# A change to a kernel

A Trainium2 kernel in raw Bass. Each change is traced through the code before it is run; then its result is given, and at the end why.

## The inputs

The reference program's inputs, by name, type and shape:

~~~text
x: float32 [6250, 128]
src: int32 [200000]
dst: int32 [200000]
edge_attr_64: float32 [200000, 64]
edge_type_8: int32 [200000]
edge_weight: float32 [200000]
L0_gnn_W: float32 [128, 128]
L0_gnn_b: float32 [128]
L1_gnn_node_proj_w: float32 [128, 128]
L1_gnn_node_proj_b: float32 [128]
L1_gnn_edge_W: float32 [2, 8, 128, 128]
L1_gnn_edge_b: float32 [2, 8, 128]
L1_gnn_gru_wih: float32 [2, 384, 128]
L1_gnn_gru_whh: float32 [2, 384, 128]
L1_gnn_gru_bih: float32 [2, 384]
L1_gnn_gru_bhh: float32 [2, 384]
L1_gnn_out_w: float32 [128, 128]
L1_gnn_out_b: float32 [128]
L2_gnn_W: float32 [8, 128, 16]
L2_gnn_a: float32 [8, 32, 1]
L2_gnn_ln_gamma: float32 [128]
L2_gnn_ln_beta: float32 [128]
L3_gnn_global_state: float32 [64]
L3_gnn_Wm1: float32 [128, 256]
L3_gnn_bm1: float32 [128]
L3_gnn_Wm2: float32 [128, 128]
L3_gnn_bm2: float32 [128]
L3_gnn_Wu1: float32 [128, 320]
L3_gnn_bu1: float32 [128]
L3_gnn_Wu2: float32 [128, 128]
L3_gnn_bu2: float32 [128]
L3_gnn_ln_g: float32 [128]
L3_gnn_ln_b: float32 [128]
~~~

## The kernel

This version passes the check below. Parts that the changes do not touch are left out, as marked.

~~~python
from contextlib import ExitStack
import concourse.bass as bass
from concourse import mybir
F32 = mybir.dt.float32
BF16 = mybir.dt.bfloat16
I32 = mybir.dt.int32
U32 = mybir.dt.uint32
ALU = mybir.AluOpType
ACT = mybir.ActivationFunctionType
AX = mybir.AxisListType.X
ds = bass.ds
P = 128
D = 128
N = 6250
E = 200000
NT = -(-N // P)
NPAD = NT * P
NLAST = N - (NT - 1) * P
TC = 7
NCH = NT // TC
CW = TC * P
GC = 14
GE = GC * P
NG = -(-E // GE)
PLAST = (E - (NG - 1) * GE) // GC
CLAST = (E - (NG - 1) * GE) % GC
SL = 4
T = 8
H = 8
HD = 16
# ... lines 31 to 33 left out
KCAP = -(-(NG * NT) // P) * P
# ... lines 35 to 41 left out
assert NT == NCH * TC and NG <= P and CLAST > 0
# ... lines 43 to 45 left out
class Chain:
    def __init__(self, eng, sem, per_turn=0, turn=0):
        self.eng, self.sem, self.n, self.base = eng, sem, 0, turn * per_turn
    def step(self, ins):
        ins.then_inc(self.sem, 1)
        self.n += 1
        self.eng.wait_ge(self.sem, self.base + self.n)
def passed(eng, tick):
    eng.sem_inc(tick, 1)
def over(ap, n):
    return ap.unsqueeze(2).to_broadcast([ap.shape[0], ap.shape[1], n])
def rows(ap, n):
    return ap.unsqueeze(1).to_broadcast([ap.shape[0], n, ap.shape[1]])
def build(nc, x, src, dst, edge_attr_64, edge_type_8, edge_weight, L0_gnn_W, L0_gnn_b, L1_gnn_node_proj_w,
# ... lines 60 to 63 left out
    V = nc.vector
# ... lines 65 to 76 left out
    def sb(ctx, name, shape, dt=F32):
        return ctx.enter_context(nc.sbuf_tensor(name, shape, dt))
    def ps(ctx, name, shape):
        return ctx.enter_context(nc.psum_tensor(name, shape, F32))
    in_stage = []
    def sems(prefix, names):
        made = [nc.alloc_semaphore(name=f"{prefix}_{n}") for n in names.split()]
        in_stage.extend(made)
        return made
# ... lines 86 to 89 left out
    with ExitStack() as whole:
# ... lines 91 to 95 left out
        iota_row = sb(whole, "iota_row", [P, P])
# ... lines 97 to 107 left out
        deg = sb(whole, "deg", [P, 2, NT])
        dinv = sb(whole, "dinv", [P, NT])
        cntinv = sb(whole, "cntinv", [P, NT])
        has = sb(whole, "has", [P, NT])
        turns_to = sb(whole, "turns_to", [1, 2 * (NCH + 1)], I32)
        S = sb(whole, "S", [P, NT, 2 * H])
        den = sb(whole, "den", [P, NT, H])
        sj_ends = sb(whole, "sj_ends", [P, 2 * H])
        real = sb(whole, "real", [P, NT])
# ... lines 117 to 120 left out
        wgt = sb(early, "wgt", [P, NG * GC])
# ... lines 122 to 124 left out
        with ExitStack() as ctx:
# ... lines 126 to 138 left out
            wps = ps(ctx, "wps", [P, 2, 512])
            sps = ps(ctx, "sps", [P, 512])
            fill, x_in, edges_in, w_in, small_in, iotas, wtp, wtc, mini, minis, made, chain, rowed = sems(
                "setup", "fill x_in edges_in w_in small_in iotas wtp wtc mini minis made chain rowed")
            with nc.Block() as block:
# ... lines 144 to 168 left out
                def _(sp):
                    sp.wait_ge(fill, 6)
                    body = E // GE * GE
                    for tile, array in ((dstI, dst), (srcI, src), (typI, edge_type_8), (wgt, edge_weight)):
# ... lines 173 to 194 left out
                    with nc.allow_non_contiguous_dma("a few columns of biases"):
                        for col, n, ap in col_loads:
                            sp.dma_start(bcol[:, col:col + n], ap).then_inc(small_in, 16)
                        for t in range(2):
                            for h in range(H):
                                sp.dma_start(acol[h * HD:(h + 1) * HD, t:t + 1],
                                             L2_gnn_a[h, t * HD:(t + 1) * HD, :]).then_inc(small_in, 16)
                    sp.wait_ge(edges_in, 12 * 16)
                    for table, tile in ((dst_d, dstI), (src_d, srcI), (row_d, rowI)):
                        if tile is rowI:
# ... lines 205 to 210 left out
                def _(pool):
                    pool.iota(iota_row[:], [[1, P]], base=0, channel_multiplier=0,
                              allow_small_or_imprecise_dtypes=True).then_inc(iotas, 1)
                    pool.iota(iota_colI[:], [[0, 1]], base=0, channel_multiplier=1).then_inc(iotas, 1)
                    pool.iota(h8[:], [[-HD, H]], base=0, channel_multiplier=1,
                              allow_small_or_imprecise_dtypes=True).then_inc(iotas, 1)
# ... lines 217 to 220 left out
                    pool.memset(wgt[:, (NG - 1) * GC:], 0.0).then_inc(fill, 1)
# ... lines 222 to 250 left out
                def _(dve):
                    own = Chain(dve, chain)
                    dve.wait_ge(iotas, 3)
                    own.step(V.tensor_copy(iota_col[:], iota_colI[:]))
                    own.step(V.memset(ones[:], 1.0))
                    V.tensor_tensor(out=ident[:], in0=iota_row[:], in1=iota_col[:].to_broadcast([P, P]),
                                    op=ALU.is_equal).then_inc(made, 1)
# ... lines 258 to 261 left out
                    own.step(V.tensor_scalar(h8[:], h8[:], float(HD), None, ALU.is_lt))
# ... lines 263 to 288 left out
        def norm(dve, own, r, sq, st, var_ready, rooted, turn, n, k):
# ... lines 290 to 292 left out
            own.step(V.tensor_tensor(out=r3, in0=r3, in1=over(st[:, 0:TC], D), op=ALU.subtract))
# ... lines 294 to 298 left out
            own.step(V.tensor_tensor(out=r3, in0=r3, in1=over(st[:, TC:2 * TC], D), op=ALU.mult))
        NORM_STEPS = 7
# ... lines 301 to 307 left out
        with ExitStack() as ctx:
# ... lines 309 to 322 left out
            before = sb(ctx, "before", [P, 3, NCH, KT])
# ... lines 324 to 326 left out
            tps = ps(ctx, "tps", [P, 2, P])
            cps = ps(ctx, "cps", [P, 8])
            lps = ps(ctx, "lps", [P, P])
            ips = ps(ctx, "ips", [P, KT, 4])
            iotas, mins, turned, nwin, cums, sels, itp, table, stored, chain, lastm, lastt, tcol, trow = sems(
                "items", "iotas mins turned nwin cums sels itp table stored chain lastm lastt tcol trow")
# ... lines 333 to 335 left out
            xp = ps(ctx, "xp", [P, CW])
            hp = ps(ctx, "hp", [P, CW])
            staged, xturned, xcopied, product, taken, split = sems("h", "staged xturned xcopied product taken split")
            with nc.Block() as block:
                @block.gpsimd
                def _(pool):
                    pool.iota(kk[:], [[1, KCAP]], base=0, channel_multiplier=0,
                              allow_small_or_imprecise_dtypes=True).then_inc(iotas, 1)
                    pool.iota(kcol[:], [[P, KT]], base=0, channel_multiplier=1,
                              allow_small_or_imprecise_dtypes=True).then_inc(iotas, 1)
                    pool.iota(kf[:], [[SL, KCAP // SL + 1]], base=0, channel_multiplier=0,
                              allow_small_or_imprecise_dtypes=True).then_inc(iotas, 1)
                    own = Chain(pool, split)
                    own.step(nc.gpsimd.memset(w4[:], 1.0))
                    own.step(nc.gpsimd.tensor_copy(w4[:, :, 0], wgt[:]))
                    own.step(nc.gpsimd.tensor_tensor(out=wr, in0=wgt[:], in1=w4[:, :, 0], op=ALU.subtract))
                    own.step(nc.gpsimd.tensor_copy(w4[:, :, 1], wr))
                    own.step(nc.gpsimd.tensor_tensor(out=wr, in0=wr, in1=w4[:, :, 1], op=ALU.subtract))
                    own.step(nc.gpsimd.tensor_copy(w4[:, :, 2], wr))
                @block.scalar
                def _(act):
                    for c in range(2):
                        act.copy(xs[:, c], X[:, c * CW:(c + 1) * CW]).then_inc(staged, 1)
                    for c in range(NCH):
# ... lines 360 to 363 left out
                        act.wait_ge(product, c + 1)
                        act.copy(HB[:, c * CW:(c + 1) * CW], hp[:]).then_inc(taken, 1)
                @block.vector
                def _(dve):
                    own = Chain(dve, chain)
# ... lines 369 to 378 left out
                    own.step(V.tensor_tensor(out=nwI[0:NG], in0=gm[0:NG, 1:2], in1=gm[0:NG, 0:1], op=ALU.subtract))
                    own.step(V.tensor_single_scalar(nwI[0:NG], nwI[0:NG], 7, op=ALU.arith_shift_right))
                    own.step(V.tensor_scalar(gm[0:NG, 2:3], nwI[0:NG], 1.0, None, ALU.add))
                    own.step(V.tensor_tensor(out=upto[:], in0=iota_row[:], in1=iota_col[:].to_broadcast([P, P]), op=ALU.is_ge))
# ... lines 383 to 385 left out
                    own.step(V.tensor_tensor(out=gm[0:NG, 4:5], in0=gm[0:NG, 3:4], in1=gm[0:NG, 2:3], op=ALU.subtract))
# ... lines 387 to 390 left out
                    dve.wait_ge(iotas, 3)
# ... lines 392 to 424 left out
                def _(pe):
                    def x_times_w(c0, c1):
                        for c in range(c0, c1):
# ... lines 428 to 434 left out
                            times(pe, hp, xT[:, c % 2], w0[:]).then_inc(product, 1)
# ... lines 436 to 458 left out
        with ExitStack() as ctx:
# ... lines 460 to 467 left out
            dps = [ps(ctx, f"dps{b}", [4, P]) for b in range(2)]
            tps = ps(ctx, "deg_tps", [P, NT, 4])
            item_ready = sems("deg", " ".join(f"item_ready{s}" for s in range(SL)))
            taken, placed, hot, product, done, chain, zeroed, turned, dsq, rooted, final, scaled, stored, late = sems(
                "deg", "taken placed hot product done chain zeroed turned dsq rooted final scaled stored late")
            with nc.Block() as block:
                @block.sync
                def _(sp):
                    n = sp.value_load(turns_to[0:1, NCH:NCH + 1], min_val=1, max_val=KCAP // SL)
                    sp.wait_ge(zeroed, 1)
                    with sp.Fori(0, n) as i:
                        for s in range(SL):
                            k = i * SL + s
                            sp.wait_ge(done, k + 1)
                            sp.dma_start(itm[:, s, :], items_d[ds(k, 1), :].to_broadcast([P, 4])
                                         ).then_inc(item_ready[s], 16)
# ... lines 484 to 489 left out
                def _(dve):
                    own = Chain(dve, chain)
# ... lines 492 to 494 left out
                    own.step(V.tensor_copy(iota_gc[:], over(iota_row[:], GC)))
                    dve.sem_inc(done, SL - 1)
                    def add_item(k, s):
                        col = dve.value_load(itm[0:1, s, 1:2], min_val=0, max_val=N - 1)
                        dve.wait_ge(product, k + 1)
                        dve.wait_ge(done, k + SL - 1)
                        passed(dve, tick)
                        V.tensor_tensor(out=acc[0:4, ds(col, P)], in0=acc[0:4, ds(col, P)], in1=dps[s % 2][:],
                                        op=ALU.add).then_inc(done, 1)
                    n = dve.value_load(turns_to[0:1, NCH:NCH + 1], min_val=1, max_val=KCAP // SL)
                    with dve.Fori(0, n) as i:
                        for s in range(SL):
                            k = i * SL + s
                            dve.wait_ge(placed, k + 1)
                            V.tensor_tensor(out=OH[:, s % 2], in0=rows(at[:, s], P), in1=iota_gc[:],
                                            op=ALU.is_equal).then_inc(hot, 1)
                            add_item(k, (s - 1) % SL)
                    add_item(n * SL, SL - 1)
                    dve.wait_ge(done, n * SL + SL)
# ... lines 514 to 525 left out
                    for c in range(NCH):
                        hb = tiles3(HB[:, c * CW:(c + 1) * CW])
                        V.tensor_tensor(out=hb, in0=hb, in1=over(dinv[:, c * TC:(c + 1) * TC], D),
# ... lines 529 to 533 left out
                def _(pool):
                    n = pool.value_load(turns_to[0:1, NCH:NCH + 1], min_val=1, max_val=KCAP // SL)
                    with pool.Fori(0, n) as i:
                        for s in range(SL):
                            pool.wait_ge(item_ready[s], i * 16 + 16)
                            passed(pool, tick)
                            g = pool.value_load(itm[0:1, s, 2:3], min_val=0, max_val=NG - 1)
                            nc.gpsimd.tensor_copy(wg[:, s], w4[:, ds(g * GC, GC), :])
                            nc.gpsimd.tensor_copy(dg[:, s], dstI[:, ds(g * GC, GC)]).then_inc(taken, 1)
                            pool.wait_ge(taken, i * SL + s + 1)
                            passed(pool, tick)
                            nc.gpsimd.tensor_scalar(at[:, s], dg[:, s], itm[:, s, 0:1], None,
                                                    ALU.subtract).then_inc(placed, 1)
# ... lines 547 to 551 left out
                def _(pe):
                    pe.wait_ge(zeroed, 1)
                    pe.matmul(dps[(SL - 1) % 2][:], zero[:, 0:4], zero[:], start=True, stop=True).then_inc(product, 1)
                    n = pe.value_load(turns_to[0:1, NCH:NCH + 1], min_val=1, max_val=KCAP // SL)
                    with pe.Fori(0, n) as i:
                        for s in range(SL):
                            k = i * SL + s
                            pe.wait_ge(hot, k + 1)
                            pe.wait_ge(done, k + SL - 1)
# ... lines 561 to 563 left out
                            mm.then_inc(product, 1)
                    pe.wait_ge(final, 1)
                    for t in range(NT):
                        mm = pe.transpose(tps[:, t, :], acc[0:4, t * P:(t + 1) * P], ident[0:4, 0:4])
                    mm.then_inc(turned, 1)
        parts.close()
        def turns(eng, to, c, body):
            t0 = eng.value_load(to[0:1, ds(c, 1)], min_val=0, max_val=KCAP // SL)
            t1 = eng.value_load(to[0:1, ds(c + 1, 1)], min_val=0, max_val=KCAP // SL)
            with eng.If(t0 < t1):
                with eng.Fori(t0, t1) as i:
                    body(i)
        def aggregate(name, table, index, stage, weighted=False, ex=None, attr=False, sl=SL):
            to = turns_to[:, (sl // SL - 1) * (NCH + 1):(sl // SL) * (NCH + 1)]
            with ExitStack() as ctx:
                ctx.callback(end_stage)
                G = sb(ctx, f"{name}_G", [P, sl, GC, D])
                OH = sb(ctx, f"{name}_OH", [P, 2, GC, P])
                idx = sb(ctx, f"{name}_idx", [P, sl, GC], I32)
# ... lines 583 to 588 stand in the diff
                gathered = sems(name, " ".join(f"gathered{s}" for s in range(sl)))
                idx_ready = sems(name, " ".join(f"idx_ready{s}" for s in range(sl)))
                item_ready, added, product, oh_ready, chain, rows_ready, acc_ready, done = sems(
                    name, "item_ready added product oh_ready chain rows_ready acc_ready done")
                if attr:
                    at_ = sb(ctx, f"{name}_at", [P, sl, GC, ED])
                    atT = sb(ctx, f"{name}_atT", [P, GC // 2, P])
                    tp = PS[:, 0:2].rearrange("p a n -> p (a n)")[:, 0:GC // 2 * P].rearrange("p (q n) -> p q n", n=P)
                    ep = [PS[:, 2 + 2 * a:4 + 2 * a].rearrange("p a n -> p (a n)")[:, 0:GC // 2 * P].rearrange(
                        "p (q n) -> p q n", n=P) for a in range(2)]
                    attr_in = sems(name, " ".join(f"attr_in{s}" for s in range(sl)))
                    turned, copied, ep_ready, summed, at_zeroed = sems(
                        name, "at_turned at_copied ep_ready summed at_zeroed")
                    full = (NG - 1) * GE
                    at_rows = edge_attr_64[0:full, :].rearrange("(g p c) f -> g p (c f)", p=P, c=GC)
                    at_last = edge_attr_64[full:full + PLAST * GC, :].rearrange("(p c) f -> p (c f)", c=GC)
                    at_rest = edge_attr_64[full + PLAST * GC:E, :].rearrange("(p c) f -> p (c f)", c=CLAST)
                run = stage(ctx, name, PS, buf, st, acc_ready, done)
                with nc.Block() as block:
                    @block.sync
                    def _(sp):
                        n = sp.value_load(to[0:1, NCH:NCH + 1], min_val=1, max_val=KCAP // sl)
                        with sp.Fori(0, n) as i:
                            for s in range(sl):
                                k = i * sl + s
                                sp.wait_ge(added, k + 1)
                                sp.dma_start(itm[:, s, :], items_d[ds(k, 1), :].to_broadcast([P, 4])
                                             ).then_inc(item_ready, 16)
                                sp.wait_ge(item_ready, k * 16 + 16)
                                passed(sp, tick)
                                g = sp.value_load(itm[0:1, s, 2:3], min_val=0, max_val=NG - 1)
                                sp.dma_start(idx[:, s, :], index[ds(g, 1), :].rearrange("a (p c) -> (a p) c", c=GC)
                                             ).then_inc(idx_ready[s], 16)
                                if attr:
                                    sp.wait_ge(at_zeroed, 1)
                                    with sp.If(g < NG - 1):
                                        g = sp.value_load(itm[0:1, s, 2:3], min_val=0, max_val=NG - 2)
                                        sp.dma_start(at_[:, s].rearrange("p c f -> p (c f)"),
                                                     at_rows[ds(g, 1)].rearrange("a p f -> (a p) f")).then_inc(attr_in[s], 32)
# ... lines 628 to 633 left out
                    def _(act):
                        def items(i):
# ... lines 636 to 640 left out
                            for s in range(sl):
                                act.wait_ge(summed, i * sl + s + 1)
                                act.activation(G[:, s], G[:, s], ACT.Relu).then_inc(rows_ready, 1)
# ... lines 644 to 646 left out
                        with act.Fori(0, NCH) as c:
                            if attr:
                                turns(act, to, c, items)
                            run.scalar(act, c)
                    @block.gpsimd
                    def _(pool):
                        n = pool.value_load(to[0:1, NCH:NCH + 1], min_val=1, max_val=KCAP // sl)
                        with pool.Fori(0, n) as i:
                            for s in range(sl):
                                pool.wait_ge(idx_ready[s], i * 16 + 16)
                                passed(pool, tick)
                                for c in range(GC):
                                    pool.indirect_dma_start(
                                        G[:, s, c, :], None, table,
                                        bass.IndirectOffsetOnAxis(ap=idx[:, s, c:c + 1].bitcast(U32), axis=0)
                                    ).then_inc(gathered[s], 16)
                    @block.vector
                    def _(dve):
                        dve.sem_inc(added, sl)
# ... lines 666 to 676 stand in the diff
                                passed(dve, tick)
# ... lines 678 to 695 stand in the diff
                                    dve.wait_ge(ep_ready, i * sl + s + 1)
                                    for a in range(2):
                                        ga = G[:, s].rearrange("p (q a) f -> p q a f", a=2)[:, :, a, :]
                                        last = V.tensor_tensor(out=ga, in0=ga, in1=ep[a], op=ALU.add)
                                    last.then_inc(summed, 1)
                            one_hot(0)
                            own_part(0)
                            for s in range(sl):
                                k = i * sl + s
                                if s + 1 < sl:
                                    one_hot(s + 1)
                                    own_part(s + 1)
                                col = dve.value_load(itm[0:1, s, 1:2], min_val=0, max_val=N - 1)
                                dve.wait_ge(product, k + 1)
# ... lines 710 to 715 stand in the diff
                            dve.wait_ge(added, t1 * sl + sl)
                            dve.sem_inc(acc_ready, 1)
                            run.vector(dve, c)
                            dve.wait_ge(done, c + 1)
                    @block.tensor
                    def _(pe):
                        def items(i):
                            def attr_turn(s):
                                pe.wait_ge(attr_in[s], i * 32 + 32)
                                for c in range(GC // 2):
                                    mm = pe.transpose(tp[:, c, :], at_[:, s, 2 * c:2 * c + 2].rearrange("p a f -> p (a f)"),
                                                      ident[:])
                                mm.then_inc(turned, 1)
                            def attr_product(s):
                                pe.wait_ge(copied, i * sl + s + 1)
                                for c in range(GC):
                                    h = c % 2 * ED
                                    mm = pe.matmul(ep[c % 2][:, c // 2, :], atT[h:h + ED, c // 2, :],
                                                   W(W_M1E)[h:h + ED, :], start=True, stop=True)
                                mm.then_inc(ep_ready, 1)
                            if attr:
# ... lines 737 to 739 left out
                            for s in range(sl):
                                k = i * sl + s
                                if attr and s + 1 < sl:
# ... lines 743 to 747 left out
                                pe.wait_ge(oh_ready, k + 1)
                                if ex is not None or attr:
                                    pe.wait_ge(rows_ready, k + 1)
                                pe.wait_ge(added, k + sl - 1)
                                for c in range(GC):
                                    mm = pe.matmul(wp[s % 2], G[:, s, c, :], OH[:, s % 2, c, :], start=c == 0, stop=c == GC - 1)
                                mm.then_inc(product, 1)
                        with pe.Fori(0, NCH) as c:
                            turns(pe, to, c, items)
                            pe.wait_ge(acc_ready, c + 1)
                            run.tensor(pe, c)
                            pe.wait_ge(done, c + 1)
# ... lines 760 to 764 left out
        def banks(PS, b, n=CW):
            return PS[:, b:b + 2].rearrange("p a n -> p (a n)")[:, 0:n]
        HW_ = CW // 2
        def transformer(ctx, name, l, PS, hs):
            tb = sb(ctx, f"{name}_tb", [P, 2, T * D])
            pp = [PS[:, 2 * s:2 * s + 2] for s in range(2)]
            tprod, = sems(name, "tprod")
            copied = sems(name, "tcopied0 tcopied1")
            stored = sems(name, "stored0 stored1")
            per = [TC - TC // 2, TC // 2]
            rows_d = trans_d[l].rearrange("(t p) f -> t p f", p=P)
            class Transformer:
# ... lines 777 to 796 left out
                def scalar(self, act, c):
                    for t in range(TC):
# ... lines 799 to 802 left out
                        act.dma_start(rows_d[ds(c * TC + t, 1)].rearrange("a p f -> (a p) f"), tb[:, s, :]
# ... lines 804 to 808 left out
        def gcn_end(ctx, name, PS, buf, st, acc_ready, done):
            st_, r, sq, xT = buf
            hs = sq
            ap_, tp, hp = banks(PS, 0), banks(PS, 2), PS[:, 4:6, 0:HW_]
            staged, turned, nchain, var_ready, rooted, normed, xturned, xcopied, hprod, hready, kept = sems(
                name, "staged turned nchain var_ready rooted normed xturned xcopied hprod hready kept")
            table = transformer(ctx, name, 0, PS, hs)
            class GcnEnd(Stage):
                before, sync = table.before, table.sync
                def scalar(self, act, c):
                    act.wait_ge(acc_ready, c + 1)
                    act.copy(st_, acc[:, ds(c * CW, CW)]).then_inc(staged, 1)
# ... lines 821 to 828 left out
                    act.sem_inc(done, 1)
# ... lines 830 to 840 left out
                def vector(self, dve, c):
                    own = Chain(dve, nchain, 4 + NORM_STEPS, c)
                    at, r3 = ds(c * CW, CW), tiles3(r)
                    dve.wait_ge(turned, c + 1)
                    own.step(V.tensor_tensor(out=r, in0=HB[:, at], in1=ap_, op=ALU.add))
                    own.step(V.tensor_tensor(out=r3, in0=r3, in1=over(dinv[:, ds(c * TC, TC)], D), op=ALU.mult))
                    own.step(V.tensor_tensor(out=r3, in0=r3, in1=rows(bias[:, B_L0, :], TC), op=ALU.add))
# ... lines 848 to 856 left out
                    assert own.n == 4 + NORM_STEPS, own.n
            return GcnEnd()
        def gru_parts(name, l, PS, buf):
            rg, zg, ng, hs = (b.rearrange("p (a n) -> p a n", a=2) for b in buf)
            gp = [PS[:, 2 * k:2 * k + 2, 0:HW_] for k in range(4)]
            gprod, gates, pre, tanhed, gchain, hready = sems(name, "gprod gates pre tanhed gchain hready")
            class Gru:
                ready = hready
                def tensor(self, pe, c):
                    for a in range(2):
                        x_ = acc[:, ds(c * CW + a * HW_, HW_)]
                        h_ = HB[:, ds(c * CW + a * HW_, HW_)]
# ... lines 869 to 881 left out
                def vector(self, dve, c):
                    own = Chain(dve, gchain, 4, c)
                    h_ = HB[:, ds(c * CW, CW)].rearrange("p (a n) -> p a n", a=2)
# ... lines 885 to 890 left out
                    own.step(V.tensor_tensor(out=rg, in0=h_, in1=ng, op=ALU.subtract))
# ... lines 892 to 895 left out
        def ggnn_next(ctx, name, PS, buf, st, acc_ready, done):
            hs = buf[3]
            kept, = sems(name, "kept")
            gru, table = gru_parts(name, 0, PS, buf), transformer(ctx, name, 1, PS, hs)
            class GgnnNext(Stage):
                before, sync = table.before, table.sync
                def scalar(self, act, c):
# ... lines 903 to 905 left out
                    act.sem_inc(done, 1)
# ... lines 907 to 910 left out
                def vector(self, dve, c):
# ... lines 912 to 914 left out
                    V.tensor_copy(HB[:, ds(c * CW, CW)], hs).then_inc(kept, 1)
                    table.vector(dve, c)
            return GgnnNext()
        def ggnn_end(ctx, name, PS, buf, st, acc_ready, done):
            r, sq, xT, hs = buf
            op_, tp, xp, sp_ = banks(PS, 0), banks(PS, 2), banks(PS, 4), PS[:, 6, 0:TC * 2 * H]
            gru = gru_parts(name, 1, PS, buf)
            oprod, nchain, var_ready, rooted, normed, xturned, xcopied, heads = sems(
                name, "oprod nchain var_ready rooted normed xturned xcopied heads")
            class GgnnEnd(Stage):
# ... lines 925 to 938 left out
                def vector(self, dve, c):
                    gru.vector(dve, c)
                    STEPS = 2 + NORM_STEPS + 1
                    own = Chain(dve, nchain, STEPS, c)
                    at, r3 = ds(c * CW, CW), tiles3(r)
                    dve.wait_ge(oprod, c + 1)
                    own.step(V.tensor_tensor(out=r, in0=X[:, at], in1=op_, op=ALU.add))
                    own.step(V.tensor_tensor(out=r3, in0=r3, in1=rows(bias[:, B_OUT, :], TC), op=ALU.add))
# ... lines 947 to 952 left out
                    own.step(V.tensor_copy(S[:, ds(c * TC, TC), :], sp_.rearrange("p (t s) -> p t s", t=TC)))
                    passed(dve, tick)
                    V.tensor_copy(HB[:, at], xp).then_inc(done, 1)
                    assert own.n == STEPS, own.n
            return GgnnEnd()
        def gat_end(ctx, name, PS, buf, st, acc_ready, done):
            st_, r, sq, xT = buf
            ap_, tp, hp = banks(PS, 0), banks(PS, 2), banks(PS, 4)
            staged, turned, nchain, var_ready, rooted, normed, xturned, xcopied, mprod, stored = sems(
                name, "staged turned nchain var_ready rooted normed xturned xcopied mprod stored")
            class GatEnd(Stage):
                def scalar(self, act, c):
                    act.wait_ge(acc_ready, c + 1)
                    act.copy(st_, acc[:, ds(c * CW, CW)]).then_inc(staged, 1)
# ... lines 967 to 977 left out
                def vector(self, dve, c):
                    STEPS = 4 + 2 * NORM_STEPS
                    own = Chain(dve, nchain, STEPS, c)
                    at, r3 = ds(c * CW, CW), tiles3(r)
# ... lines 982 to 984 left out
                    own.step(V.tensor_tensor(out=r3, in0=r3, in1=rows(bias[:, B_GAMMA, :], TC), op=ALU.mult))
                    own.step(V.tensor_tensor(out=r3, in0=r3, in1=rows(bias[:, B_BETA, :], TC), op=ALU.add))
# ... lines 987 to 992 left out
                    V.tensor_tensor(out=tiles3(HB[:, at]), in0=tiles3(hp), in1=rows(bias[:, B_M1, :], TC),
                                    op=ALU.add).then_inc(done, 1)
                    assert own.n == STEPS, own.n
                def sync(self, sp):
                    for c in range(NCH):
                        sp.wait_ge(done, c + 1)
# ... lines 999 to 1002 left out
        def mpnn_end(ctx, name, PS, buf, st, acc_ready, done):
            as_, xs, xT, u = buf
            r, sq = xs, as_
            tp, xp, mp = banks(PS, 0), banks(PS, 2), banks(PS, 4)
            staged, turned, xcopied, uprod, nchain, hidden, delta, var_ready, rooted, stored = sems(
                name, "staged turned xcopied uprod nchain hidden delta var_ready rooted stored")
            class MpnnEnd(Stage):
                def scalar(self, act, c):
                    act.wait_ge(acc_ready, c + 1)
                    act.copy(as_, acc[:, ds(c * CW, CW)])
                    act.copy(xs, X[:, ds(c * CW, CW)]).then_inc(staged, 1)
# ... lines 1014 to 1028 left out
                def vector(self, dve, c):
                    STEPS = 10 + 2 * NORM_STEPS
                    own = Chain(dve, nchain, STEPS, c)
                    at, att, r3, u3 = ds(c * CW, CW), ds(c * TC, TC), tiles3(r), tiles3(u)
                    dve.wait_ge(uprod, c + 1)
                    own.step(V.tensor_tensor(out=u3, in0=tiles3(mp), in1=over(cntinv[:, att], D), op=ALU.mult))
                    own.step(V.tensor_tensor(out=u, in0=u, in1=xp, op=ALU.add))
                    own.step(V.tensor_tensor(out=r3, in0=over(has[:, att], D), in1=rows(bias[:, B_V, :], TC), op=ALU.mult))
                    own.step(V.tensor_tensor(out=u, in0=u, in1=r, op=ALU.add))
                    own.step(V.tensor_tensor(out=u3, in0=u3, in1=rows(bias[:, B_U1, :], TC), op=ALU.add))
# ... lines 1039 to 1041 left out
                    own.step(V.tensor_tensor(out=r3, in0=r3, in1=rows(bias[:, B_U2, :], TC), op=ALU.add))
                    norm(dve, own, r, sq, st, var_ready, rooted, c, 2, 0)
                    own.step(V.tensor_tensor(out=r3, in0=r3, in1=rows(bias[:, B_LNG, :], TC), op=ALU.mult))
                    own.step(V.tensor_tensor(out=r3, in0=r3, in1=rows(bias[:, B_LNB, :], TC), op=ALU.add))
# ... lines 1046 to 1048 left out
                    V.tensor_copy(X[:, at], r).then_inc(done, 1)
                    assert own.n == STEPS, own.n
                def sync(self, sp):
                    for c in range(NCH):
                        sp.wait_ge(done, c + 1)
# ... lines 1054 to 1059 left out
        aggregate("gcn_edges", gcn_d, src_d, gcn_end, weighted=True, sl=2 * SL)
# ... lines 1061 to 1063 left out
        with ExitStack() as ctx:
            ctx.callback(end_stage)
            sjm = sb(ctx, "sjm", [P, NT, 2 * H])
            below = sb(ctx, "below", [P, NT])
            A = sb(ctx, "A", [P, NT, 2 * H])
            J = sb(ctx, "J", [P, NT, 2 * H])
            J3 = sb(ctx, "J3", [P, NT, 3, 2 * H], BF16)
# ... lines 1071 to 1074 left out
            mp = ps(ctx, "mp", [P, P])
            bp = ps(ctx, "bp", [P, 2 * H])
            iotas, maxed, turned, diag, spread, tables, stored, chain = sems(
                "max", "iotas maxed turned diag spread tables stored chain")
            with nc.Block() as block:
                @block.gpsimd
                def _(pool):
                    pool.iota(real[:], [[P, NT]], base=0, channel_multiplier=1,
                              allow_small_or_imprecise_dtypes=True).then_inc(iotas, 1)
                @block.vector
                def _(dve):
                    own = Chain(dve, chain)
                    own.step(V.memset(zr[:], 0.0))
                    dve.wait_ge(iotas, 1)
                    own.step(V.tensor_scalar(real[:], real[:], float(N), None, ALU.is_lt))
                    own.step(V.tensor_scalar(below[:], real[:], 3e38, -3e38, ALU.mult, ALU.add))
                    own.step(V.tensor_tensor(out=sjm[:, :, 0:H], in0=S[:, :, H:2 * H], in1=over(real[:], H), op=ALU.mult))
                    own.step(V.tensor_scalar(sjm[:, :, H:2 * H], sjm[:, :, 0:H], -1.0, None, ALU.mult))
                    own.step(V.tensor_tensor(out=sjm[:], in0=sjm[:], in1=over(below[:], 2 * H), op=ALU.add))
# ... lines 1094 to 1100 left out
                    own.step(V.tensor_tensor(out=J[:, :, 0:H], in0=S[:, :, 0:H], in1=rows(sj_ends[:, 0:H], NT), op=ALU.add))
# ... lines 1102 to 1105 left out
                    for a in range(3):
                        own.step(V.tensor_copy(J3[:, :, a, :], J[:]))
                        own.step(V.tensor_tensor(out=J[:], in0=J[:], in1=J3[:, :, a, :], op=ALU.subtract))
# ... lines 1109 to 1124 left out
        ex = sb(gat, "ex", [P, NG * GC * H])
        NX, NQ = 4, GC // 2
        assert SL * NQ % NX == 0
        def spare(k, w=H, n=1):
            at = 2 * GE + k * NT * H
            return acc[:, at:at + n * NT * w].rearrange("p (t h) -> p t h", h=w)
        low, b_lo, b_hi, b_now = (spare(k) for k in range(4))
        sm = spare(4, 2 * H)
        lows = acc[:, ACCW - 1:ACCW]
        assert 2 * GE + 6 * NT * H < ACCW
        def attention(name):
            sl = 2 * SL
            with ExitStack() as ctx:
                ctx.callback(end_stage)
                G = sb(ctx, f"{name}_G", [P, sl, GC, 2 * H])
                dr = sb(ctx, f"{name}_dr", [P, 2, GE], I32)
                ohT = sb(ctx, f"{name}_ohT", [P, GC, P], BF16)
                ohl = [acc[:, b * GE:(b + 1) * GE].rearrange("p (c n) -> p c n", c=GC) for b in range(2)]
                exh = sb(ctx, f"{name}_exh", [P, NX, 2, NT, H])
                sjw = sb(ctx, f"{name}_sjw", [P, sl, 3, 2 * H], BF16)
                idx = sb(ctx, f"{name}_idx", [P, sl, GC], I32)
                srch = sb(ctx, f"{name}_srch", [P, GC], I32)
                srcl = sb(ctx, f"{name}_srcl", [P, GC], I32)
                itm = sb(ctx, f"{name}_itm", [P, sl, 4], I32)
                e_ = sb(ctx, f"{name}_e_", [P, GC, H])
                x_ = sb(ctx, f"{name}_x_", [P, GC, H])
                em = sb(ctx, f"{name}_em", [P, GC, H])
# ... lines 1152 to 1157 stand in the diff
                        tested, counted = sems(
                    name, "item_ready done window_in oht_ready sj_ready chain diff exped exh_ready exh_free zeroed summed tested counted")
                with nc.Block() as block:
                    @block.sync
                    def _(sp):
                        n = sp.value_load(turns_to[0:1, 2 * NCH + 1:2 * NCH + 2], min_val=1, max_val=KCAP // sl)
                        with sp.Fori(0, n) as i:
                            for s in range(sl):
                                k = i * sl + s
                                sp.wait_ge(done, k + 1)
                                sp.dma_start(itm[:, s, :], items_d[ds(k, 1), :].to_broadcast([P, 4])
                                             ).then_inc(item_ready, 16)
                                sp.wait_ge(item_ready, k * 16 + 16)
                                passed(sp, tick)
                                g = sp.value_load(itm[0:1, s, 2:3], min_val=0, max_val=NG - 1)
                                col = sp.value_load(itm[0:1, s, 1:2], min_val=0, max_val=N - 1)
                                sp.dma_start(idx[:, s, :], src_d[ds(g, 1), :].rearrange("a (p c) -> (a p) c", c=GC)
                                             ).then_inc(idx_ready[s], 16)
                                sp.wait_ge(oht_ready, k + 1)
                                sp.dma_start(dr[:, s % 2], dst_d[ds(g, 1), :].to_broadcast([P, GE])).then_inc(window_in, 16)
                                sp.dma_start(sjw[:, s].rearrange("p a h -> p (a h)"), sj_d[ds(col, P), :]).then_inc(window_in, 16)
# ... lines 1179 to 1198 left out
                    def _(pe):
                        pe.wait_ge(zeroed, 1)
                        pe.matmul(dp[:], zero[:, 0:P], zero[:], start=True, stop=False, skip_group_check=True)\
                            .then_inc(exh_free, NX + NQ)
                        n = pe.value_load(turns_to[0:1, 2 * NCH + 1:2 * NCH + 2], min_val=1, max_val=KCAP // sl)
                        with pe.Fori(0, n) as i:
# ... lines 1205 to 1210 left out
                            spread_sj(0)
                            for s in range(sl):
                                if s + 1 < sl:
                                    spread_sj(s + 1)
                                for q in range(NQ):
                                    pe.wait_ge(exh_ready, (i * sl + s) * NQ + q + 1)
                                    for c in range(2):
                                        mm = pe.matmul(dp[:], ohl[s % 2][:, 2 * q + c, :],
                                                       exh[:, (s * NQ + q) % NX, c].rearrange("p t h -> p (t h)"),
                                                       start=False, stop=False, skip_group_check=True)
                                    mm.then_inc(exh_free, 1)
                        pe.matmul(dp[:], zero[:, 0:P], zero[:], start=False, stop=True, skip_group_check=True).then_inc(summed, 1)
                        if name == "at":
                            pe.wait_ge(tested, 1)
                            pe.matmul(jps[0][0:1, 0, 0:1], lows, ones[:, 0:1], start=True, stop=True).then_inc(counted, 1)
                    @block.vector
                    def _(dve):
                        dve.sem_inc(done, sl)
# ... lines 1229 to 1240 stand in the diff
                                V.tensor_scalar(ohT[:], dr[:, s % 2].rearrange("n (p c) -> n c p", c=GC), itm[:, s, 0:1], iota_colI[:, 0:1],
                                                ALU.subtract, ALU.is_equal).then_inc(oht_ready, 1)
                            window_hot(0)
                            for s in range(sl):
                                k = i * sl + s
                                jp = jps[s % 2]
                                dve.wait_ge(idx_ready[s], i * 16 + 16)
                                own.step(V.tensor_single_scalar(srcl[:], idx[:, s, :], P - 1, op=ALU.bitwise_and))
                                own.step(V.tensor_single_scalar(srch[:], idx[:, s, :], 7, op=ALU.arith_shift_right))
                                passed(dve, tick)
                                g = dve.value_load(itm[0:1, s, 2:3], min_val=0, max_val=NG - 1)
                                dve.wait_ge(gathered[s], i * 16 * GC + 16 * GC)
                                dve.wait_ge(sj_ready, k + 1)
                                own.step(V.tensor_tensor(out=x_[:], in0=G[:, s, :, 0:H], in1=jp[:, :, 0:H], op=ALU.add))
                                own.step(V.scalar_tensor_tensor(out=e_[:], in0=x_[:], scalar=ALPHA, in1=x_[:], op0=ALU.mult, op1=ALU.max))
# ... lines 1256 to 1262 stand in the diff
                                own.step(V.tensor_tensor(out=em[:], in0=x_[:], in1=jp[:, :, H:2 * H], op=ALU.mult))
                                for q in range(NQ):
                                    dve.wait_ge(exh_free, (k + 1) * NQ + q + 1)
# ... lines 1266 to 1272 stand in the diff
                                own.step(V.tensor_tensor(out=exg, in0=exg, in1=em[:], op=ALU.add))
                                dve.sem_inc(done, 1)
                            assert own.n == STEPS, own.n
                        dve.wait_ge(summed, 1)
                        V.tensor_copy(den[:].rearrange("p t h -> p (t h)"), dp[:]).then_inc(zeroed, 1)
                        dve.wait_ge(zeroed, 2)
                        if name == "at":
                            V.scalar_tensor_tensor(out=low, in0=den[:], scalar=DEN_LOW, in1=over(real[:], H), op0=ALU.is_lt,
                                                   op1=ALU.mult).then_inc(zeroed, 1)
                            dve.wait_ge(zeroed, 3)
                            V.tensor_reduce(lows, low.rearrange("p t h -> p (t h)"), AX, ALU.add).then_inc(tested, 1)
                            dve.wait_ge(counted, 1)
                            V.tensor_scalar(rounds[:], jps[0][0:1, 0, 0:1], 0.0, float(ROUNDS), ALU.is_gt,
                                            ALU.mult).then_inc(zeroed, 1)
                            dve.wait_ge(zeroed, 4)
        attention("at")
        _, (n_rounds,) = nc.values_load_multi_w_load_instructions(rounds[:], min_val=0, max_val=ROUNDS,
                                                                   bass_reorder=False)
        with nc.If(n_rounds > 0):
            nc.all_engine_barrier()
            with ExitStack() as ctx:
                ctx.callback(end_stage)
                ends, = sems("ends", "ends")
                with nc.Block() as block:
                    @block.vector
                    def _(dve):
                        own = Chain(dve, ends)
                        own.step(V.tensor_copy(b_now, rows(sj_ends[:, 0:H], NT)))
                        own.step(V.tensor_copy(b_hi, rows(sj_ends[:, 0:H], NT)))
                        own.step(V.tensor_scalar(b_lo, rows(sj_ends[:, H:2 * H], NT), -1.0, None, ALU.mult))
            with nc.Fori(0, ROUNDS):
                with ExitStack() as ctx:
                    ctx.callback(end_stage)
                    chain, drawn, stored = sems("draw", "chain drawn stored")
                    with nc.Block() as block:
                        @block.vector
                        def _(dve):
                            own = Chain(dve, chain)
                            own.step(V.tensor_scalar(low, den[:], DEN_LOW, None, ALU.is_lt))
                            own.step(V.tensor_tensor(out=sm[:, :, 0:H], in0=b_now, in1=b_hi, op=ALU.subtract))
                            own.step(V.tensor_tensor(out=sm[:, :, 0:H], in0=sm[:, :, 0:H], in1=low, op=ALU.mult))
                            own.step(V.tensor_tensor(out=b_hi, in0=b_hi, in1=sm[:, :, 0:H], op=ALU.add))
                            own.step(V.tensor_tensor(out=sm[:, :, 0:H], in0=b_now, in1=b_lo, op=ALU.subtract))
# ... lines 1316 to 1321 left out
                            own.step(V.scalar_tensor_tensor(out=sm[:, :, 0:H], in0=sm[:, :, 0:H], scalar=0.5, in1=b_now,
                                                            op0=ALU.mult, op1=ALU.subtract))
# ... lines 1324 to 1335 left out
        with ExitStack() as ctx:
            ctx.callback(end_stage)
            chain, scaled, stored = sems("heads", "chain scaled stored")
            with nc.Block() as block:
                @block.vector
                def _(dve):
                    own = Chain(dve, chain)
                    own.step(V.tensor_scalar(den[:], den[:], 1e-30, None, ALU.max))
                    own.step(V.reciprocal(den[:], den[:]))
                    hb = HB[:].rearrange("p (q j) -> p q j", j=HD)
                    V.tensor_tensor(out=hb, in0=hb, in1=over(den[:].rearrange("p t h -> p (t h)"), HD),
# ... lines 1347 to 1352 left out
        aggregate("gat_edges", heads_d, src_d, gat_end, ex=ex)
        gat.close()
        aggregate("mpnn_edges", msg_d, src_d, mpnn_end, attr=True, sl=2 * SL)
# ... lines 1356 to 1374 left out
~~~

## The check

Each version is built for the chip and then run in the instruction-level simulator with its race detector on. The run must end, and the outputs must be finite and agree with the reference within bounds. A version can fail by a data race, a semaphore race, a deadlock, NaN or inf, wrong values, a read of memory that it has not written, or a refusal by the build. The simulator fills memory that was never written with NaN and refuses most reads of bytes that still belong to an earlier tile. The race detector takes semaphore waits and drains, with what follows from them, as order. Queue order serves between TensorE's matmuls and transposes, except in the row-tile case below; on another engine it does not order a compute instruction's write after an earlier compute instruction's read, whatever the distance. It also counts as data races, when nothing orders them, two engines on one PSUM bank and 32-partition quadrant, reads included; two matmuls from different row tiles of one tiling mode into one bank and quadrant; and two Pool instructions in which different Q7 cores both read or both write the same 16 partitions, the cores being counted from each operand's start partition. A wait on an engine's compute instruction covers its earlier compute instructions. Most reads of SBUF or PSUM bytes last written under another tensor's name are refused, padding included.

## Change 1, to the kernel above

~~~diff
--- before.py
+++ after.py
@@ -583,6 +583,8 @@
                 itm = sb(ctx, f"{name}_itm", [P, sl, 4], I32)
                 PS = ps(ctx, f"{name}_PS", [P, 8, 512])
                 wp = [PS[:, 6, 0:P], PS[:, 7, 0:P]]
+                iotap = PS[:, 6, 2 * P:3 * P]
+                wexp = [PS[:, 7, 2 * P + a * GC * H:2 * P + (a + 1) * GC * H] for a in range(2)]
                 OHf = OH[:].rearrange("p a c n -> p (a c n)")
                 buf = [OHf[:, k * CW:(k + 1) * CW] for k in range(4)]
                 st = sb(ctx, f"{name}_st", [P, 2 * TC])
@@ -666,11 +668,13 @@
                         if attr:
                             V.memset(at_[:], 0.0).then_inc(at_zeroed, 1)
                         V.memset(acc[:], 0.0).then_inc(chain, 1)
-                        first = 1
+                        V.tensor_copy(iotap, iota_row[:]).then_inc(chain, 1)
+                        first = 2
                         dve.wait_ge(chain, first)
                         def items(i):
                             own = Chain(dve, chain)
-                            own.base = i * sl + first
+                            STEPS = sl * (2 * weighted + (ex is not None))
+                            own.base = i * STEPS + first
                             g = [None] * sl
                             def one_hot(s):
                                 dve.wait_ge(item_ready, (i * sl + s) * 16 + 16)
@@ -678,18 +682,21 @@
                                 g[s] = dve.value_load(itm[0:1, s, 2:3], min_val=0, max_val=NG - 1)
                                 oh = V.scalar_tensor_tensor(
                                     out=OH[:, s % 2], in0=over(dstI[:, ds(g[s] * GC, GC)], P), scalar=itm[:, s, 0:1],
-                                    in1=rows(iota_row[:], GC), op0=ALU.subtract, op1=ALU.is_equal)
+                                    in1=rows(iotap, GC), op0=ALU.subtract, op1=ALU.is_equal)
                                 if weighted:
                                     own.step(oh)
+                                    wp_ = wexp[s % 2][:, 0:GC]
+                                    own.step(V.tensor_copy(wp_, wgt[:, ds(g[s] * GC, GC)]))
                                     oh = V.tensor_tensor(out=OH[:, s % 2], in0=OH[:, s % 2],
-                                                         in1=over(wgt[:, ds(g[s] * GC, GC)], P), op=ALU.mult)
+                                                         in1=over(wp_, P), op=ALU.mult)
                                 oh.then_inc(oh_ready, 1)
                             def own_part(s):
                                 if ex is not None:
+                                    own.step(V.tensor_copy(wexp[s % 2], ex[:, ds(g[s] * GC * H, GC * H)]))
                                     dve.wait_ge(gathered[s], i * 16 * GC + 16 * GC)
                                     V.tensor_tensor(out=G[:, s].rearrange("p c (h j) -> p (c h) j", h=H),
                                                     in0=G[:, s].rearrange("p c (h j) -> p (c h) j", h=H),
-                                                    in1=over(ex[:, ds(g[s] * GC * H, GC * H)], HD),
+                                                    in1=over(wexp[s % 2], HD),
                                                     op=ALU.mult).then_inc(rows_ready, 1)
                                 if attr:
                                     dve.wait_ge(gathered[s], i * 16 * GC + 16 * GC)
@@ -710,6 +717,7 @@
                                 dve.wait_ge(added, k + sl)
                                 V.tensor_tensor(out=acc[:, ds(col, P)], in0=acc[:, ds(col, P)], in1=wp[s % 2],
                                                 op=ALU.add).then_inc(added, 1)
+                            assert own.n == STEPS, own.n
                         with dve.Fori(0, NCH) as c:
                             turns(dve, to, c, items)
                             t1 = dve.value_load(to[0:1, ds(c + 1, 1)], min_val=0, max_val=KCAP // sl)
@@ -1152,6 +1160,7 @@
                 zero = sb(ctx, f"{name}_zero", [P, NT * H])
                 jps = [ps(ctx, f"{name}_jp{b}", [P, GC, 2 * H]) for b in range(2)]
                 dp = ps(ctx, f"{name}_dp", [P, NT * H])
+                iotap = ps(ctx, f"{name}_iotap", [P, P])
                 gathered = sems(name, " ".join(f"gathered{s}" for s in range(sl)))
                 idx_ready = sems(name, " ".join(f"idx_ready{s}" for s in range(sl)))
                 item_ready, done, window_in, oht_ready, sj_ready, chain, diff, exped, exh_ready, exh_free, zeroed, summed, \
@@ -1229,12 +1238,13 @@
                         dve.sem_inc(oht_ready, 2)
                         V.memset(zero[:], 0.0).then_inc(zeroed, 1)
                         V.memset(ex[:], 0.0).then_inc(chain, 1)
-                        dve.wait_ge(chain, 1)
+                        V.tensor_copy(iotap[:], iota_row[:]).then_inc(chain, 1)
+                        dve.wait_ge(chain, 2)
                         n = dve.value_load(turns_to[0:1, 2 * NCH + 1:2 * NCH + 2], min_val=1, max_val=KCAP // sl)
                         STEPS = sl * 7
                         with dve.Fori(0, n) as i:
                             own = Chain(dve, chain)
-                            own.base = i * STEPS + 1
+                            own.base = i * STEPS + 2
                             def window_hot(s):
                                 k = i * sl + s
                                 dve.wait_ge(window_in, k * 32 + 32)
@@ -1256,7 +1266,7 @@
                                 own.step(V.tensor_tensor(out=e_[:], in0=e_[:], in1=G[:, s, :, H:2 * H], op=ALU.subtract))
                                 V.tensor_scalar(e_[:], e_[:], E_TOP, None, ALU.min).then_inc(diff, 1)
                                 dve.wait_ge(exh_free, k * NQ + NX)
-                                V.tensor_tensor(out=ohl[s % 2], in0=over(srcl[:], P), in1=rows(iota_row[:], GC), op=ALU.is_equal)
+                                V.tensor_tensor(out=ohl[s % 2], in0=over(srcl[:], P), in1=rows(iotap[:], GC), op=ALU.is_equal)
                                 if s + 1 < sl:
                                     window_hot(s + 1)
                                 dve.wait_ge(exped, k + 1)
@@ -1266,7 +1276,7 @@
                                     for c in range(2):
                                         j = 2 * q + c
                                         last = V.scalar_tensor_tensor(
-                                            out=exh[:, (s * NQ + q) % NX, c], in0=over(iota_row[:, 0:NT], H),
+                                            out=exh[:, (s * NQ + q) % NX, c], in0=over(iotap[:, 0:NT], H),
                                             scalar=srch[:, j:j + 1], in1=rows(em[:, j, :], NT), op0=ALU.is_equal, op1=ALU.mult)
                                     last.then_inc(exh_ready, 1)
                                 exg = ex[:, ds(g * GC * H, GC * H)].rearrange("p (c h) -> p c h", h=H)
~~~

### Trace

1. The hunks, in order.
- Aggregate, allocations: `iotap = PS[:, 6, 2 * P:3 * P]` is columns 256-383 of bank 6. `wexp[a]` is in bank 7, columns 256-367 and 368-479.
- Aggregate, DVE prologue: a copy of `iota_row` into `iotap`, `first` 1 to 2, and a base computed from `STEPS`.
- `one_hot` and `own_part`: `in1` becomes `iotap`. The weights and `ex` are first copied into `wexp[s % 2]`, each as a chain step.
- `items`: an assertion on `own.n`.
- Attention, allocations: a new PSUM tensor `iotap` [P, P].
- Attention, DVE prologue: a copy into it, the wait at 2, base plus 2.
- Attention, `ohl` and `exh`: both now read the PSUM `iotap`.

2. Is `iotap` written before its first read in the aggregate, and does anything overwrite it? `V.tensor_copy(iotap, iota_row[:]).then_inc(chain, 1)` and the memset of `acc` bring `chain` to 2, and `dve.wait_ge(chain, first)` waits for 2. The name is `PS` for both write and read. `wp[0]` takes columns 0-127 of bank 6. `sp_` in `ggnn_end` takes `TC*2*H` = 112 columns of bank 6, so 0-111. The other printed stage regions stop at bank 5: `banks(PS, 4)` is banks 4-5, and the gru's `gp[3]` is banks 6-7 with `HW_` = 448 columns. This last one needs a correction.

3. Correction for the gru. `gp = [PS[:, 2 * k:2 * k + 2, 0:HW_] for k in range(4)]` with k = 3 is `PS[:, 6:8, 0:448]`. `CW` = 7*128 = 896 and `HW_` = 448. That covers columns 256-383 of bank 6, which is `iotap`, and `wexp`. `gru_parts` is used in `ggnn_next` and `ggnn_end`, and the copy into `iotap` is made only once, before `with dve.Fori(0, NCH) as c`. The gru matmuls that would write `gp[3]` are in left-out lines, though four regions are declared for it. If they write it for c = 0, the one-hot tests of c = 1 compare against gate values instead of 0..127. This is a wrong-value fault in a later aggregate, behind `gcn_edges`.

4. Are the new operands legal? The one-hot instruction has `in0` from `dstI` and the scalar from `itm` in SBUF, `in1` in PSUM. The weight multiply has `OH` in SBUF and `wp_` in PSUM. The `ex` multiply has `G` in SBUF and `wexp` in PSUM. In attention, `srcl` and `em` are in SBUF beside `iotap`. One tensor input from PSUM each, fp32 writes, VectorE only: legal. Widths: `GC*H` = 112, so `wexp[1]` ends at 256+224 = 480, inside 512.

5. Chain counts. For gcn, `weighted=True` and `ex=None`: `STEPS` = 8*2 = 16, and each of the eight `one_hot` calls makes two steps, the one-hot and the copy. Turn 0 starts at 2 and ends at 18; turn 1 has base 18. For gat, `sl` = 4 and `STEPS` = 4, one step per `own_part`. For ggnn and mpnn, 0 printed steps. The assertions hold and the waits follow the increments. Attention: 2 prologue increments, base `i*56 + 2`. Closed.

6. Does anything order the DVE's reads of bank 6 against TensorE's writes of bank 6? Take `gcn_edges`, `sl` = 8, i = 0.
DVE: `one_hot(0)` ends with the multiply that brings `oh_ready` to 1. `own_part(0)` does nothing. In the loop at s = 0, `if s + 1 < sl: one_hot(s + 1)` comes before `dve.wait_ge(product, k + 1)`. So `one_hot(1)` waits only on `item_ready` >= 32, which SyncE supplies, and then issues the instruction with `in1=rows(iotap, GC)`, a read of bank 6 on 128 partitions.
PE: for k = 0 it waits `oh_ready` >= 1 (met by `one_hot(0)`). `ex` is None and `attr` false, so there is no `rows_ready` wait. `added` >= 0+8-1 = 7 is met by `dve.sem_inc(added, sl)`, which gives 8. It then issues 14 matmuls into `wp[0]` = `PS[:, 6, 0:P]`, bank 6, all four quadrants.
Nothing printed makes these matmuls wait for `one_hot(1)`, or `one_hot(1)` wait for them: product 1 is awaited only after it. The lines left out of the PE body sit under the `attr` conditions as printed.

7. Do disjoint columns excuse this? `wp[0]` is 0-127 and `iotap` 256-383, no common byte. The Trainium skill's PSUM page says a collision goes by bank and 32-partition quadrant, disjoint columns included, with no arbitration by the hardware. The check counts two engines on one bank and quadrant as a race, reads included. The suspicion stands.

8. A middle trip, s = 1, k = 1. PE writes `wp[1]` in bank 7 once `oh_ready` is 2 and `added` is 8. DVE has passed product 1 and added item 0, then runs `one_hot(2)` before product 2. Its copy into `wexp[0]` writes bank 7 and its multiply reads it. A second unordered pair. At s = 2 the bank 6 pair recurs. At s = 7 no `one_hot(8)` follows, and DVE waits for product 8 first, so that trip is clean. In gat the copy into `wexp` repeats the bank 7 pair.

9. Attention. The readers of the new `iotap` are on DVE only, and it has its own tensor. `jps` needs 14*16*4 = 896 bytes each, `dp` 49*8*4 = 1568. With a bank each and one for `iotap` that is four banks of eight, beside nothing else printed. Whether tensors are placed bank by bank or packed is not printed, so bank sharing with `dp` or `jps` is left open. The first stage's finding does not need it.

10. Weighing. The build sees legal operands and no growth in SBUF. Step 6 is met in the first aggregate at its first item, with no wait in either direction, so a race detector based on ordering sees it on every schedule. The possible wrong values of step 3 come in a later aggregate. The forecast is a PSUM bank race between the DVE's `iotap` read in `one_hot(1)` and the PE's matmuls into `wp[0]`.

Verdict before the run: it fails with a data race (chance of passing: 3 in 100).

### Result

The version failed with a data race.

~~~text
PsumBankConflict: PSUM bank conflict (core 0): PE WRITE(gcn_edges_PS) and the earlier DVE READ(gcn_edges_PS) both use PSUM bank 6, partitions 0-31, and nothing orders them: the earlier instruction is DVE instruction #314 and engine PE is only synchronized with DVE instructions through #313.
Prior Instruction I-2077 : DVE TensorScalarPtr out=[dt.float32@gcn_edges_OH_set+1792:[[3584, 128], [1, 1792]]] in=[dt.int32@dstI_set:R[DVE_tmp_2082][[1568, 128], [1, 14], [0, 128]], dt.int32@gcn_edges_itm_set+4:[[32, 128], [1, 1]], dt.float32@gcn_edges_PS_set+3328:[[4096, 128], [0, 14], [1, 128]]] op0=AluOpType.subtract reverse0=False op1=AluOpType.is_equal reverse1=False apply_transpose=False is_tensor_scalar_addr=False is_scalar_tensor_tensor=True is_tensor_tensor_scan=False negate_second_output=False  update:S[gcn_edges_chain]++1
Current Instruction I-2623 :  PE Matmult wait:S[gcn_edges_added]>=R[PE_tmp_2620] out=[dt.float32@gcn_edges_PS_set+3072:[[4096, 128], [1, 128]]] in=[dt.float32@gcn_edges_OH_set:[[3584, 128], [1, 128]], dt.float32@gcn_edges_G_set:[[14336, 128], [1, 128]]] start_tensor_calc=True stop_tensor_calc=False tile_size=(128, 128) tile_position=(0, 0) 
~~~

## Trying a fix

Step 6 found it: DVE #314 is `one_hot(1)` reading `iotap` (offset 3328, bank 6), and PE's Matmult writes `wp[0]` (offset 3072), synchronized only through #313. Step 8's `wexp` pairs and step 3's overwrite by `gp[3]` need mending too.

~~~diff
--- before.py
+++ after.py
@@ -584,6 +584,6 @@
                 PS = ps(ctx, f"{name}_PS", [P, 8, 512])
                 wp = [PS[:, 6, 0:P], PS[:, 7, 0:P]]
-                iotap = PS[:, 6, 2 * P:3 * P]
-                wexp = [PS[:, 7, 2 * P + a * GC * H:2 * P + (a + 1) * GC * H] for a in range(2)]
+                iotap = iota_row[:] if attr else PS[:, 5, 0:P]
+                wexp = [PS[:, 5, P + a * GC * H:P + (a + 1) * GC * H] for a in range(2)]
                 OHf = OH[:].rearrange("p a c n -> p (a c n)")
                 buf = [OHf[:, k * CW:(k + 1) * CW] for k in range(4)]
@@ -591,6 +591,6 @@
                 gathered = sems(name, " ".join(f"gathered{s}" for s in range(sl)))
                 idx_ready = sems(name, " ".join(f"idx_ready{s}" for s in range(sl)))
-                item_ready, added, product, oh_ready, chain, rows_ready, acc_ready, done = sems(
-                    name, "item_ready added product oh_ready chain rows_ready acc_ready done")
+                item_ready, added, product, oh_ready, chain, rows_ready, acc_ready, done, laid = sems(
+                    name, "item_ready added product oh_ready chain rows_ready acc_ready done laid")
                 if attr:
                     at_ = sb(ctx, f"{name}_at", [P, sl, GC, ED])
@@ -669,6 +669,5 @@
                             V.memset(at_[:], 0.0).then_inc(at_zeroed, 1)
                         V.memset(acc[:], 0.0).then_inc(chain, 1)
-                        V.tensor_copy(iotap, iota_row[:]).then_inc(chain, 1)
-                        first = 2
+                        first = 1
                         dve.wait_ge(chain, first)
                         def items(i):
@@ -720,4 +719,8 @@
                             assert own.n == STEPS, own.n
                         with dve.Fori(0, NCH) as c:
+                            if not attr:
+                                V.tensor_copy(iotap, iota_row[:]).then_inc(laid, 1)
+                                dve.wait_ge(laid, c + 1)
+                                passed(dve, tick)
                             turns(dve, to, c, items)
                             t1 = dve.value_load(to[0:1, ds(c + 1, 1)], min_val=0, max_val=KCAP // sl)
~~~

Bank 5 belongs to DVE alone during non-attr items. `acc_ready` orders its reads before the stage, and `done` should order the next copy after it; `laid` guards that copy. With `attr`, `tp`, `ep` and `wp` take all eight banks, so the test reads `iota_row`. The columns end at 352. Risks are one more semaphore, left-out stage lines that may touch bank 5 past `done`, and bank placement in attention. Chance of passing: 84 in 100.

The patched version passed the check.

The run confirms that no bank race is left in any aggregate, and the attention hunks passed with it; the patched version was not run on a chip. The patch cures the fault and gives up the PSUM operand of `one_hot` in `mpnn_edges`. That `gp[3]` overwrites `iotap` rests on left-out matmuls, and that `done` covers a stage's use of bank 5 on left-out lines. The added `passed(dve, tick)` was not tested alone.

## Why change 1 failed

The rule that decides the case comes from the check: two engines in one bank and 32-partition quadrant need an order, reads included, and disjoint columns are no excuse.

In the passing kernel before the change, the test read `iota_row` in SBUF. The DVE's only access to `wp` in `items` came after `product`, and PE's reuse waited for `added`.

A chip could be harmed: the Trainium skill's PSUM page says overlapping accesses raise `PSUM_COLLISION` and colliding reads mostly return wrong data.

The trace in hindsight. The forecast was right, and step 6 decided it. Step 2 was false in "The other printed stage regions stop at bank 5"; `gp[3]` is `PS[:, 6:8, 0:448]`, as step 3 itself corrected. Step 3 was also too wide where it has `gp[3]` cover `wexp`: the region stops at column 447 of bank 7, and `wexp[1]` runs to 479. Step 6 says more than is printed in "The lines left out of the PE body sit under the `attr` conditions as printed": in `gcn_edges` PE reads `G` with no printed wait for the gather, so such a wait must be among the left-out lines. A wait for the gather does not order PE after `one_hot(1)`, so the finding holds. Step 3's overwrite of `iotap` by the gru rests on left-out matmuls and was not reached in the failing run; the patched version does not keep that fault, since it copies `iotap` anew for each `c` and fills `wexp` before each use. Step 8's bank 7 pair was not reported either, and is gone with `wexp` in bank 5. Step 9 left the placement of the attention tensors open; the failing run stopped earlier, in `gcn_edges`, and the patched version passed with those hunks unchanged.

To carry over. When a constant or scratch operand moves from SBUF into spare columns of a PSUM bank, check which accesses by other engines, reads included, reach that bank and quadrant with no order against the operand's writes and reads, as when one engine works ahead on the next item, and whether a later stage overwrites the columns.
